# Two transformer layers with linear attention and mixture-of-experts feed-forward parts

A Trainium2 kernel in raw Bass, and a series of changes to it. Each change is traced through the code, then its result is given.

Layer 0 runs in passes `f0(b, ...)`, most of which mix the `pre` steps of a coming batch with the `res` steps of batch `b - 1`; at the end of the `res` steps the `gpsimd` engine scatters the normalised rows of `xn1` into the DRAM buffer `rows`, 128 rows to a page. The second phase works through 112 groups of four pages: `load_rows` brings a group into `xg`, the tensor, scalar and vector engines run the expert matrices on it, and `store_y` writes the group to `y_d`, from which `s_gather` later fetches each token's eight results. Both DRAM buffers are filled with zeros beforehand by `clear`, a DMA from the tile `zero`. Every engine has its own instruction stream, and only semaphores order them; `Seen` computes the counts that many of the waits need.

## The inputs

The reference program's inputs, by name, type and shape:

~~~text
L0_attn_x: float32 [8, 512, 128]
L0_attn_wq: float32 [128, 128]
L0_attn_wk: float32 [128, 128]
L0_attn_wv: float32 [128, 128]
L0_attn_wo: float32 [128, 128]
L0_ffn_Wg: float32 [8, 128]
L0_ffn_W1: float32 [8, 352, 128]
L0_ffn_W2: float32 [8, 128, 352]
L0_ffn_W3: float32 [8, 352, 128]
L1_attn_Wq: float32 [128, 128]
L1_attn_Wk: float32 [128, 128]
L1_attn_Wv: float32 [128, 128]
L1_attn_lambda_params: float32 [4]
L1_attn_g1: float32 [128]
L1_attn_g2: float32 [8]
L1_attn_g3: float32 [128]
L1_attn_W1: float32 [128, 128]
L1_attn_W2: float32 [128, 128]
L1_ffn_router_w: float32 [160, 128]
L1_ffn_expert_bias: float32 [160]
L1_ffn_w_gate: float32 [160, 64, 128]
L1_ffn_w_down: float32 [160, 128, 64]
L1_ffn_w_gate_shared: float32 [64, 128]
L1_ffn_w_down_shared: float32 [128, 64]
~~~

## The kernel

This version passes the check below. Parts that the changes do not touch are left out, as marked.

~~~python
import concourse.bass as bass
from concourse import mybir
from contextlib import ExitStack
import numpy as np
F32 = mybir.dt.float32
BF16 = mybir.dt.bfloat16
I32, U32 = mybir.dt.int32, mybir.dt.uint32
ALU = mybir.AluOpType
ACT = mybir.ActivationFunctionType
AX = mybir.AxisListType
P = 128
D = 128
NB = 8
L = 512
T = L // P
H = 16
HD = D // H
HA = HD + 1
E0, HID0 = 8, 352
U0 = E0 * HID0 // P
E1, INTER = 160, 64
TOPK1 = 8
LAG = 2
RH = 3
TILES = E1 + NB * L * TOPK1 // P
Q = 4
GROUPS = 2 * -(-TILES // (2 * Q * NB))
NG = GROUPS * NB
NJ = NG * Q
JB = -(-NJ // P)
MORE_PAGES = L * TOPK1 // P
FIRST_PAGES = E1 + MORE_PAGES
assert FIRST_PAGES + (NB - 1) * MORE_PAGES <= NJ and NJ % (NB - 1) == 0
LN_EPS = 1e-5
ATT_EPS = 1e-6
RMS_EPS = float(np.finfo(np.float32).eps)
LAMBDA_INIT = 0.8 - 0.6 * float(np.exp(-0.3 * 0))
SCALE1 = 1.0 / float(np.sqrt(D // 2))
PER_BATCH = dict(
    xn0_ready=1, xn0T_ps=1, xn0T_ready=1, lg0_ps=1, e0_in=1, e0_ready=1, cw0_ready=1, cw0T_ps=1, cw0T_ready=1,
    rot_ready=1, s_rot_ready=1,
    qkv0_ps=T, rope_ready=T, v0_ready=T, qk0_ready=T, qkT0_ps=T, qkT0_ready=T, qm_ready=T, sc_ps=4 * T, at_ready=4 * T,
    av_ps=T, o0_ready=T, state_read=T - 1, state_ready=T - 1, oT_ps=T, oT_ready=T, sT0_ps=1, sT0_ready=1,
    gT0_ready=1, pT0_ready=1, p0_ps=1, x1_ready=1, xn1_ready=1, xn1T_ps=1, xn1T_ready=1, lg1_ps=1,
    lg1a_ready=1, lg1b_ready=1, probs_ready=1, chosen_ready=1, rank_ps=1, ranka_read=1, rankb_read=1, run_ready=1,
# ... lines 46 to 48 left out
    a1T_ps=T, a1T_ready=1, h1_ps=1, gl_ready=1, o1_ps=1, s1_ready=1, sg_ps=1, sg_ready=1, sh_ps=1, sh_ready=1,
    xt_ps=GROUPS, xt_ready=GROUPS, gt_ps=GROUPS, gt_ready=GROUPS, ht_ps=GROUPS, ht_ready=GROUPS, y_ps=GROUPS, y_ready=GROUPS,
    idxc_ready=1, w8_ready=2 * T, sum_ready=2, g1_ready=2, out_ready=2, gathered_used=2 * T,
    rsq_in=3 + 0, rsq_ready=3 + 0, rsq1_in=2 * T, rsq1_ready=2 * T,
    x_loaded=16, xr_loaded=16, x1_stored=16, xn1T_stored=16, pp_stored=16, scattered=16 * T * TOPK1,
    xin_loaded=16, s1_stored=16, sh_stored=16, rows0_loaded=16 * GROUPS // 2,
    rows1_loaded=16 * GROUPS // 2, y_stored=16 * GROUPS,
    ppf_loaded=16 * 2 * T, x1f_loaded=32, s1f_loaded=32, shf_loaded=32, gath0=16 * TOPK1 * T, gath1=16 * TOPK1 * T,
    out_stored=32,
    dve_link=0, dve_link2=0, dve_link3=0, pool_link=1, pool_link3=2 * T,
)
LINKS = dict(dve_link=105, dve_link2=41, dve_link3=124)
class Seen:
    def __init__(self, sems):
        self.sems, self.count, self.reg, self.first = sems, {n: 0 for n in sems}, None, 0
        self.readers = {}
    def value(self, name, count):
        if self.reg is None:
            return count
        return (self.reg - self.first) * self.sems[name][1] + count
    def next(self, name, by=1):
        self.count[name] += by
        for names in self.readers.values():
            if name in names:
                names.remove(name)
        return self.sems[name][0], self.value(name, self.count[name])
    def lag(self, name, by):
        c = self.count[name] + 1 - by
        return None if c <= 0 and self.reg is None else (self.sems[name][0], self.value(name, c))
    def bank(self, bank):
        return [self.next(n) for n in list(self.readers.pop(bank, []))]
    def loop(self, reg, first):
        self.reg, self.first, self.entry = reg, first, dict(self.count)
    def loop_end(self, trips):
# ... lines 83 to 87 left out
STEPS = {0: ["res_silu"], 1: ["res_gate"], 3: ["res_T"], 4: ["res_add"], 6: ["res_norm"], 9: ["xn1_T", "res_r1"],
# ... lines 89 to 96 left out
RES = {"res_silu", "res_gate", "res_T", "res_add", "res_norm", "res_r1", "xn1_T", "xn1T_copy", "router1", "probs1",
# ... lines 98 to 107 left out
LATE = {("a1_T", T - 1), ("a1T_copy", 0), ("ffh1", 0), ("gelu1", 0), ("ffo1", 0), ("s1", 0)}
FIRST_END = NB // 2
ENDS = {0: [("load_pp", 0), ("load_pp", 1), ("weigh", 7), ("load_s1", 1), ("end_sum", 1)], 1: [("load_pp", 2), ("end_out", 1), "idxc"],
# ... lines 111 to 119 left out
LATE_END = {("weigh", 7), ("load_s1", 1), ("end_sum", 1), ("end_out", 1), ("store_out", 1)}
ENDING = {"load_pp", "load_rest", "load_s1", "gather", "weigh", "end_sum", "end_out", "store_out", "idxc"}
# ... lines 122 to 129 left out
def beside(table, u, want):
    for s in table.get(u, []):
        name, t = s if isinstance(s, tuple) else (s, 0)
        if kind(name, t) in want:
            yield name, t
def build(nc, a, out):
    ctx = ExitStack()
    with ctx:
        def sb(name, shape, dt=F32):
            return ctx.enter_context(nc.sbuf_tensor(name, shape, dt))
        def dram(name, shape, dt=F32):
            return nc.dram_tensor(name, shape, dt, kind="Internal").ap()
        w1_0, w3_0 = sb("w1_0", [P, U0 * P]), sb("w3_0", [P, U0 * P])
        w2_0 = sb("w2_0", [P, U0, D])
        wg_1 = sb("wg_1", [P, E1 * INTER])
        wd_1 = sb("wd_1", [P, E1 // 2 * D])
        wgs, wds = sb("wgs", [P, INTER]), sb("wds", [INTER, D])
        wqkv0, wo0, wr0 = sb("wqkv0", [P, 3 * D]), sb("wo0", [P, D]), sb("wr0", [P, E0])
        wqkv1, wf1, wf2, wr1 = sb("wqkv1", [P, 3 * D]), sb("wf1", [P, D]), sb("wf2", [P, D]), sb("wr1", [P, E1])
        bias1, g1c, g2r, g3r, lam = sb("bias1", [P, E1]), sb("g1c", [P, 1]), sb("g2r", [P, HD]), sb("g3r", [P, D]), sb("lam", [P, 4])
        ident, identb = sb("ident", [P, P]), sb("identb", [P, P], BF16)
        before, onesb = sb("before", [P, P], BF16), sb("onesb", [P, P], BF16)
        cosr, sinr = sb("cosr", [P, T, HD]), sb("sinr", [P, T, HD])
        causal, headm, blockd = sb("causal", [P, P]), sb("headm", [P, 4]), sb("blockd", [P, H * HA])
        sel0 = sb("sel0", [3 * E0, U0 * P], BF16)
        jcol, hid = sb("jcol", [P, JB]), sb("hid", [P, 1])
        zero = sb("zero", [P, D])
        neg_half, pause, ppause = sb("neg_half", [P, H]), sb("pause", [P, 1]), sb("ppause", [P, 1])
        xs, xn0, xn0Tn, xn0T = sb("xs", [P, T, D]), sb("xn0", [P, T, D]), sb("xn0Tn", [P, L]), sb("xn0T", [P, L])
        st, mv, rs = sb("st", [P, T, 6]), sb("mv", [P, T, 2]), sb("rs", [P, T])
        mx0, l0, e0, sm0 = sb("mx0", [P, T]), sb("l0", [P, T, E0]), sb("e0", [P, T, E0]), sb("sm0", [P, T])
        sc0, m80, sr0 = sb("sc0", [P, T, 14]), sb("m80", [P, T, 8]), sb("sr0", [P, T, 14])
        cwf0, cwr0, cwp0 = sb("cwf0", [P, T, E0]), sb("cwr0", [P, T, E0]), sb("cwp0", [P, T, 3, E0], BF16)
        cw0Tn, cw0T = sb("cw0Tn", [3 * E0, L], BF16), sb("cw0T", [3 * E0, L], BF16)
        rA, rB, rr, qk, vaug = sb("rA", [P, 2 * D]), sb("rB", [P, 2 * D]), sb("rr", [P, 2 * D]), sb("qk", [P, 2 * D]), sb("vaug", [P, H, HA])
        qkT, qm, att = sb("qkT", [P, 2 * P]), sb("qm", [P, 4, P]), sb("att", [P, 4, 4 * P])
        attf = att[:].rearrange("p g c -> p (g c)")
        dn, rc, o0, oT = sb("dn", [P, H]), sb("rc", [P, H]), sb("o0", [P, H, HD]), sb("oT", [P, L])
        state, stmp = sb("state", [P, H * HA]), sb("stmp", [P, H * HA])
        sT0n, sT0, gT, pT = sb("sT0n", [P, L]), sb("sT0", [P, L]), sb("gT", [P, L]), sb("pT", [P, L])
        hs, hw = sb("hs", [P, 2, L]), sb("hw", [P, RH, L])
        xr, x1n, xn1, xn1Tn = sb("xr", [P, T, D]), sb("x1n", [P, T, D]), sb("xn1", [P, T, D]), sb("xn1Tn", [P, L])
        ms1, r1, r1all, s8, s8all = sb("ms1", [P, T]), sb("r1", [P, T]), sb("r1all", [P, NB, T]), sb("s8", [P, T]), sb("s8all", [P, NB, T])
        pp = sb("pp", [P, 2, T, E1])
# ... lines 174 to 196 left out
        kv1, at1, sq1, ss1, rd1, a1 = sb("kv1", [P, HD, HD]), sb("at1", [P, H, HD]), sb("sq1", [P, H, HD]), sb("ss1", [P, H]), sb("rd1", [P, 1]), sb("a1", [P, H, HD])
        a1b, a1T, gl, s1b, sg, shb = xn1, oT, sT0, x1n, pT, xr
        idxc, s8c = sb("idxc", [P, 2, T * 8], U32), sb("s8c", [P, 2, T])
        xg = w1_0[:, 0:2 * Q * D].rearrange("p (r q d) -> p r q d", r=2, q=Q)
        h1d = w1_0[:, 2 * Q * D:3 * Q * D].rearrange("p (q s i) -> p q s i", q=Q, s=2)
        xgTt, hT, ys = xn0T, xn0Tn, hs
        y8 = w2f[:, 0:2048].rearrange("p (r k d) -> p r k d", r=2, k=8)
        terms = hw[:].rearrange("p a b -> p (a b)")[:, 0:TOPK1 * E1].rearrange("p (k e) -> p k e", e=E1)
        w8, g1 = sb("w8", [P, T, 8]), w1_0[:, 2048:2560]
        acc = w1_0[:, 1536:2048].rearrange("p (t d) -> p t d", t=T)
        x1f, s1f, shf, outs = (w3_0[:, i * T * D:(i + 1) * T * D].rearrange("p (t d) -> p t d", t=T) for i in range(4))
        rows = dram("rows", (NJ * P, D))
        y_d = dram("y_rows", (NG * Q * P, D))
        tab_d = dram("tile_table", (2, JB * P), I32)
        x1_d, s1_d, sh_d = dram("x1_d", (NB, P, T, D)), dram("s1_d", (NB, P, T, D)), dram("sh_d", (NB, P, T, D))
        xn1T_d, pp_d = dram("xn1T_d", (NB, P, L)), dram("pp_d", (NB, P, 2, T, E1))
        ps = {n: ctx.enter_context(nc.psum_tensor(n, [P, 512], F32)) for n in ("G0", "G1", "B", "V", "ACC", "U", "X0", "X1")}
        G, B, V = [ps["G0"], ps["G1"]], ps["B"], ps["V"]
        ACC, U, X0, X1 = ps["ACC"], ps["U"], ps["X0"], ps["X1"]
        sems = {n: (ctx.enter_context(nc.semaphore(n)), LINKS.get(n, per)) for n, per in PER_BATCH.items()}
        sem = {n: s for n, (s, _) in sems.items()}
        loaded = {n: ctx.enter_context(nc.semaphore(f"{n}_loaded")) for n in ("small", "f0", "w1", "zeros", "rest_zeros", "tab")}
        once = {n: ctx.enter_context(nc.semaphore(n)) for n in ("const_ready", "zero_ready", "coef_in", "coef_exp", "half_in", "half_ps",
                                                                "tab_ready", "tab_out", "half_ready", "phase2", "yst0", "yst1", "neg_ready")}
        small = [(wqkv0, "wqkv0"), (wr0, "wr0"), (ident, "ident"), (identb, "identb"), (cosr, "cosr"), (sinr, "sinr"),
                 (causal, "causal"), (headm, "headm"), (blockd, "blockd"), (wo0, "wo0"), (sel0, "sel0"),
                 (wqkv1, "wqkv1"), (wf1, "wf1"), (wf2, "wf2"), (wr1, "wr1"), (bias1, "bias1"), (g1c, "g1c"),
                 (g2r, "g2r"), (g3r, "g3r"), (lam, "lam"), (before, "before"), (onesb, "onesb"), (jcol, "jcol"), (hid, "hid")]
        x_v = a["x"].rearrange("(b t p) d -> b p t d", b=NB, p=P)
        out_v = out.rearrange("(b t p) d -> b p t d", b=NB, p=P)
        block = ctx.enter_context(nc.Block())
        def layer0(seen, fori, f0):
            f0(-1, False, {"pre"})
            f0(0, True, {"pre"})
            f0(1, True, {"res", "pre"})
            f0(2, True, {"res", "pre"})
            with fori(3, NB - 1) as g:
                seen.loop(g, 3)
                f0(g, True, {"res", "pre"})
                seen.loop_end(NB - 4)
            f0(NB - 1, True, {"res"})
            f0(NB, False, {"res"})
        def layer1_passes(seen, fori, f):
            f(0, {"pre"})
            with fori(1, FIRST_END) as b:
                seen.loop(b, 1)
                f(b, {"pre", "late"})
                seen.loop_end(FIRST_END - 1)
            f(FIRST_END, {"pre", "late", "end"})
            with fori(FIRST_END + 1, NB) as b:
                seen.loop(b, FIRST_END + 1)
                f(b, {"pre", "late", "end", "late_end"})
                seen.loop_end(NB - FIRST_END - 1)
        def ended(b, half):
            return (b - FIRST_END) * 2 + half
        def done(eng, name, n):
            if not (isinstance(n, int) and n < 0):
                eng.wait_ge(sem[name], n + 1)
        def settled(eng, seen, name, by=1):
            if seen.count[name]:
                eng.wait_ge(sem[name], seen.value(name, seen.count[name]))
            seen.next(name, by)
        @block.sync
        def _(sp):
            seen = Seen(sems)
            def load(dst, src, name):
                sp.dma_start(dst, src).then_inc(sem[name], 16)
            load(xs[:], x_v[0], "x_loaded")
            load(xr[:], x_v[0], "xr_loaded")
            for t, n in small:
                sp.dma_start(t[:], a[n]).then_inc(loaded["small"], 16)
            for t, n in ((w1_0, "w1_0"), (w3_0, "w3_0"), (w2_0, "w2_0")):
                sp.dma_start(t[:], a[n]).then_inc(loaded["f0"], 16)
            sp.wait_ge(once["zero_ready"], 1)
            def clear(pages_d, first, n, name):
                sp.dma_start(pages_d.rearrange("(j p) d -> p j d", p=P)[:, bass.ds(first, n), :], zero[:].unsqueeze(1).broadcast_to([P, n, D]))\
                    .then_inc(loaded[name], 16)
            clear(rows, 0, FIRST_PAGES, "zeros")
            used = FIRST_PAGES + (NB - 1) * MORE_PAGES
            clear(rows, used, NJ - used, "rest_zeros")
            for t, n in ((wg_1, "wg_1"), (wd_1, "wd_1"), (wgs, "wgs"), (wds, "wds")):
                sp.dma_start(t[:], a[n]).then_inc(loaded["w1"], 16)
            def f0(b, units, want, more_x=True):
                if "res" in want:
                    sp.wait_ge(*seen.next("x1_ready"))
                    load(x1_d[b - 1], x1n[:], "x1_stored")
                    if not (isinstance(b, int) and b >= NB):
                        load(xr[:], x_v[b], "xr_loaded")
                if "pre" in want:
                    sp.wait_ge(*seen.next("xn0_ready"))
                    if more_x:
                        load(xs[:], x_v[b + 2], "x_loaded")
                if "res" in want:
                    sp.wait_ge(*seen.next("xn1T_ready"))
                    load(xn1T_d[b - 1], xn1Tn[:], "xn1T_stored")
                    sp.wait_ge(*seen.next("places_ready"))
                    load(pp_d[b - 1], pp[:], "pp_stored")
                if units and "res" in want:
                    clear(rows, (b - 1) * MORE_PAGES + FIRST_PAGES, MORE_PAGES, "zeros")
                    clear(y_d, (b - 1) * (NJ // (NB - 1)), NJ // (NB - 1), "rest_zeros")
            f0(-1, False, {"pre"})
            f0(0, True, {"pre"})
            f0(1, True, {"res", "pre"})
            f0(2, True, {"res", "pre"})
            with sp.Fori(3, NB - 2) as g:
                seen.loop(g, 3)
                f0(g, True, {"res", "pre"})
                seen.loop_end(NB - 5)
            f0(NB - 2, True, {"res", "pre"}, more_x=False)
            f0(NB - 1, True, {"res"})
            f0(NB, False, {"res"})
            sp.wait_ge(once["tab_ready"], 1)
            sp.dma_start(tab_d.rearrange("f (k p) -> p f k", p=P), tabi[:], allow_slow_non_contiguous=True).then_inc(once["tab_out"], 16)
            sp.wait_ge(once["tab_out"], 16)
            for f in range(2):
                sp.dma_start(tabs[f], tab_d[f:f + 1, :]).then_inc(loaded["tab"], 16)
            sp.wait_ge(loaded["tab"], 32)
            sp.wait_ge(sem["scattered"], 16 * T * TOPK1 * NB)
            sp.wait_ge(loaded["zeros"], 16 * NB)
            sp.wait_ge(loaded["rest_zeros"], 16 * NB)
            sp.wait_ge(sem["x1_stored"], 16 * NB)
            sp.wait_ge(sem["xn1T_stored"], 16 * NB)
            sp.wait_ge(sem["pp_stored"], 16 * NB)
            rows_v = rows.rearrange("(g q p) d -> g p q d", q=Q, p=P)
            def load_rows(n, par):
                done(sp, "xt_ps", n - 2)
                load(xg[:, par, :, :], rows_v[n], f"rows{par}_loaded")
            y_v = y_d.rearrange("(g q p) d -> g p q d", q=Q, p=P)
            def store_y(n, par):
                done(sp, "y_ready", n)
                sp.dma_start(y_v[n], ys[:, par, :].rearrange("p (q d) -> p q d", q=Q)).then_inc(once[f"yst{par}"], 16)
            LAGY = 5
            def s_load_pp(i, b):
                if seen.count["ppf_loaded"] >= 16 * T:
                    sp.wait_ge(*seen.next("w8_ready"))
                seen.next("ppf_loaded", 16)
                load(pp[:, :, i % T, :], pp_d[ended(b, i // T)][:, :, i % T, :], "ppf_loaded")
            def s_load_rest(half, b):
                load(x1f, x1_d[ended(b, half)], "x1f_loaded")
                load(shf, sh_d[ended(b, half)], "shf_loaded")
            def s_load_s1(half, b):
                sp.wait_ge(sem["s1_stored"], (ended(b, half) + 1) * 16)
                load(s1f, s1_d[ended(b, half)], "s1f_loaded")
            def s_store_out(half, b):
                sp.wait_ge(*seen.next("out_ready"))
                load(out_v[ended(b, half)], outs, "out_stored")
            steps = {n[2:]: f for n, f in locals().items() if n.startswith("s_")}
            def ends(b, u, want):
                for name, i in beside(STEPS1, u, want):
                    if name in steps:
                        steps[name](i, b - 1 if (name, i) in LATE_END else b)
# ... lines 348 to 376 left out
        def _(pe):
            seen = Seen(sems)
            def reuse(bank):
                for s, v in seen.bank(bank):
                    pe.wait_ge(s, v)
# ... lines 382 to 505 left out
            def s_xg(t):
                pe.wait_ge(*seen.next("xg_ready"))
# ... lines 508 to 530 left out
            steps = {n[2:]: f for n, f in locals().items() if n.startswith("s_")}
            def others(table, u, want):
                for name, t in beside(table, u, want):
                    if name in steps:
                        steps[name](t)
            def f0(b, units, want):
                if isinstance(b, int) and b == 0:
                    pe.wait_ge(loaded["f0"], 48)
                if units:
                    pe.wait_ge(*seen.next("rot_ready"))
                for s in range(4 * (U0 + LAG)):
                    u, part = divmod(s, 4)
                    if units and u < U0 and part == 0:
                        free = seen.lag("g_ps", 2)
                        if free:
                            pe.wait_ge(sem["silu_ready"], free[1])
                        nc.tensor.matmul(G[u % 2][:, :], w1_0[:, u * P:(u + 1) * P], xn0T[:], start=True, stop=True).then_inc(sem["g_ps"], 1)
                        seen.next("g_ps")
                    if units and u < U0 and part == 1:
                        free = seen.lag("up_ps", 1)
                        if free:
                            pe.wait_ge(sem["hu_ready"], free[1])
                        nc.tensor.matmul(U[:, :], w3_0[:, u * P:(u + 1) * P], xn0T[:], start=True, stop=True).then_inc(sem["up_ps"], 1)
                        seen.next("up_ps")
                    if units and u < U0 and part == 2:
                        free = seen.lag("b_ps", 1)
                        if free:
                            pe.wait_ge(sem["hw_ready"], free[1])
                        nc.tensor.matmul(B[:, :], sel0[:, u * P:(u + 1) * P], cw0T[:], start=True, stop=True).then_inc(sem["b_ps"], 1)
                        seen.next("b_ps")
                    if units and u >= LAG and part == 3:
                        v = u - LAG
                        if v == 0:
                            reuse("ACC")
                        pe.wait_ge(*seen.next("hw_ready"))
                        nc.tensor.matmul(ACC[:, :], w2_0[:, v, :], hw[:, v % RH, :], start=(v == 0), stop=(v == U0 - 1))\
                            .then_inc(sem["acc_done" if v == U0 - 1 else "down_done"], 1)
                    others(STEPS, s, want)
                if units:
                    seen.readers["ACC"] = ["gT0_ready"]
            pe.wait_ge(loaded["small"], 16 * len(small))
            pe.wait_ge(once["const_ready"], 1)
            layer0(seen, pe.Fori, f0)
# ... lines 574 to 579 left out
            pe.wait_ge(once["half_ready"], 1)
            pe.wait_ge(loaded["w1"], 64)
            pe.wait_ge(loaded["tab"], 32)
            pe.wait_ge(once["phase2"], 1)
            def columns(field, n, high):
# ... lines 585 to 588 left out
            def group(n, b, u, stages):
                def has(k):
                    return k in stages and not (isinstance(b, int) and b == 0 and u < k)
                if has(0):
                    pe.wait_ge(sem[f"rows{u % 2}_loaded"], (b * (GROUPS // 2) + u // 2 + 1) * 16)
                    done(pe, "xt_ready", n - 1)
                    for q in range(Q):
                        last = nc.tensor.transpose(G[0][:, q * P:(q + 1) * P], xg[:, u % 2, q, :], ident[:])
                    last.then_inc(sem["xt_ps"], 1)
                if has(1):
                    done(pe, "xt_ready", n - 1)
                    done(pe, "gt_ready", n - 2)
                    at = columns(0, n - 1, (E1 - 1) * INTER)
                    for q in range(Q):
                        last = nc.tensor.matmul(B[:, q * INTER:(q + 1) * INTER], xgTt[:, q * P:(q + 1) * P],
                                                wg_1[:, bass.ds(at[q], INTER)], start=True, stop=True)
                    last.then_inc(sem["gt_ps"], 1)
                if has(2):
                    done(pe, "gt_ready", n - 2)
                    done(pe, "ht_ready", n - 3)
                    for q in range(Q):
                        last = nc.tensor.transpose(V[:, q * P:(q + 1) * P], h1d[:, q, :, :].rearrange("p a i -> p (a i)"), ident[:])
                    last.then_inc(sem["ht_ps"], 1)
                if has(3):
                    done(pe, "ht_ready", n - 3)
                    done(pe, "y_ready", n - 4)
                    at = columns(1, n - 3, (E1 // 2 - 1) * D)
                    for q in range(Q):
                        last = nc.tensor.matmul(ACC[:, q * P:(q + 1) * P], hT[:, q * P:(q + 1) * P],
                                                wd_1[:, bass.ds(at[q], D)], start=True, stop=True)
                    last.then_inc(sem["y_ps"], 1)
            def layer1(b, want):
                for u in range(GROUPS):
                    group(b * GROUPS + u, b, u, {0, 1, 2, 3})
                    others(STEPS1, u, want)
            layer1_passes(seen, pe.Fori, layer1)
            for k in range(1, 4):
                group(NG - 1 + k, NB, 10 ** 6, set(range(k, 4)))
            for last in ({"late"}, {"late_end"}):
                for u in range(GROUPS):
                    others(STEPS1, u, last)
        @block.scalar
        def _(act):
            seen = Seen(sems)
            def copy(dst, src, after, name):
                if after:
                    act.wait_ge(*seen.next(after))
                nc.scalar.activation(dst, src, ACT.Copy).then_inc(sem[name], 1)
            def s_xn0T_copy(t):
                settled(act, seen, "rot_ready")
                copy(xn0Tn[:], X0[:, :], "xn0T_ps", "xn0T_ready")
            def s_exp0(t):
                act.wait_ge(*seen.next("e0_in"))
                nc.scalar.activation(e0[:], l0[:], ACT.Exp).then_inc(sem["e0_ready"], 1)
            def s_cw0T_copy(t):
                copy(cw0Tn[:], X1[:, :].bitcast(BF16)[0:3 * E0, 0:L], "cw0T_ps", "cw0T_ready")
# ... lines 645 to 648 left out
            def s_qkT_copy(t):
                copy(qkT[:], X1[:, 0:2 * P], "qkT0_ps", "qkT0_ready")
            def s_oT_copy(t):
                copy(oT[:, t * P:(t + 1) * P], X1[:, 0:P], "oT_ps", "oT_ready")
            def s_s0(t):
                settled(act, seen, "s_rot_ready")
                copy(sT0n[:], X0[:, :], "sT0_ps", "sT0_ready")
            def s_res_silu(t):
                act.wait_ge(*seen.next("acc_done"))
                nc.scalar.activation(gT[:], ACC[:, :], ACT.Silu).then_inc(sem["gT0_ready"], 1)
            def s_xn1T_copy(t):
                settled(act, seen, "xn1T_stored", 16)
                copy(xn1Tn[:], X1[:, :], "xn1T_ps", "xn1T_ready")
# ... lines 662 to 670 left out
            def s_shared_up(t):
                act.wait_ge(*seen.next("sg_ps"))
                nc.scalar.activation(sg[0:INTER, :], U[0:INTER, :], ACT.Silu).then_inc(sem["sg_ready"], 1)
# ... lines 674 to 677 left out
            def s_a1T_copy(t):
                act.wait_ge(*seen.next("a1T_ps", T))
                nc.scalar.activation(a1T[:], X1[:, :], ACT.Copy).then_inc(sem["a1T_ready"], 1)
            def s_end_sum(half):
                act.wait_ge(*seen.next("sum_ready"))
                nc.scalar.activation(g1, acc.rearrange("p t d -> p (t d)"), ACT.Silu).then_inc(sem["g1_ready"], 1)
            def s_gelu1(t):
                act.wait_ge(*seen.next("h1_ps"))
                nc.scalar.activation(gl[:], U[:, :], ACT.Gelu).then_inc(sem["gl_ready"], 1)
            steps = {n[2:]: f for n, f in locals().items() if n.startswith("s_")}
            def others(table, u, want):
                for name, t in beside(table, u, want):
                    if name in steps:
                        steps[name](t)
            def f0(b, units, want):
                for s in range(4 * U0):
                    u, part = divmod(s, 4)
                    if units and part == (1 if s > 4 else 1):
                        act.wait_ge(*seen.next("g_ps"))
                        if u >= 2:
                            act.wait_ge(*seen.next("hw_ready"))
                        nc.scalar.activation(hs[:, u % 2, :], G[u % 2][:, :], ACT.Silu).then_inc(sem["silu_ready"], 1)
                    others(STEPS, s, want)
                if units:
                    seen.next("hw_ready", 2)
# ... lines 703 to 705 left out
            def group(n, b, u, stages):
                def has(k):
                    return k in stages and not (isinstance(b, int) and b == 0 and u < k)
                if has(0):
                    done(act, "xt_ps", n)
                    done(act, "gt_ps", n - 1)
                    nc.scalar.activation(xgTt[:], G[0][:, :], ACT.Copy).then_inc(sem["xt_ready"], 1)
                if has(1):
                    done(act, "gt_ps", n - 1)
                    done(act, "ht_ps", n - 2)
                    nc.scalar.activation(h1d[:], B[:, 0:Q * INTER].rearrange("p (q i) -> p q i", q=Q).unsqueeze(2)
                                         .broadcast_to([P, Q, 2, INTER]), ACT.Silu).then_inc(sem["gt_ready"], 1)
                if has(3):
                    done(act, "y_ps", n - 3)
                    par = (u - 3) % 2 if u < 10 ** 6 else (n - 3) % 2
                    if not (isinstance(b, int) and b == 0 and u < 5):
                        k = (b * (GROUPS // 2) + (u - 3) // 2) if u < 10 ** 6 else (n - 3) // 2
                        act.wait_ge(once[f"yst{par}"], k * 16)
                    nc.scalar.activation(ys[:, par, :], ACC[:, :], ACT.Copy).then_inc(sem["y_ready"], 1)
            def layer1(b, want):
                for u in range(GROUPS):
                    group(b * GROUPS + u, b, u, {0, 1, 3})
                    others(STEPS1, u, want)
# ... lines 729 to 736 left out
        def _(pool):
            seen = Seen(sems)
            def rsqrt(v, name="rsq"):
                pool.wait_ge(*seen.next(name + "_in"))
                nc.gpsimd.tensor_tensor(v, v, neg_half[:, 0:v.shape[1]], ALU.pow).then_inc(sem[name + "_ready"], 1)
            def waited(name):
                if seen.count[name]:
                    pool.wait_ge(sem[name], seen.value(name, seen.count[name]))
                seen.next(name)
                nc.gpsimd.tensor_tensor(ppause[:], neg_half[:, 0:1], neg_half[:, 0:1], ALU.mult).then_inc(sem[name], 1)
            def s_norm0a(t):
                rsqrt(rs[:])
            def s_res_add(t):
                rsqrt(rs[:])
            def s_res_norm(t):
                rsqrt(r1[:])
            def s_scatter(t):
                pool.wait_ge(*seen.next("idx_ready"))
                waited("pool_link")
                for t in range(T):
                    for k in range(TOPK1):
                        pool.indirect_dma_start(rows, bass.IndirectOffsetOnAxis(ap=idx[:, t * 8 + k:t * 8 + k + 1], axis=0), xn1[:, t, :], None)\
                            .then_inc(sem["scattered"], 16)
            step_of = [0]
            def s_gather(i):
                if i == 0:
                    pool.wait_ge(*seen.next("idxc_ready"))
                if i % T == 0:
                    groups = FIRST_PAGES // Q + ended(step_of[0], i // T) * (MORE_PAGES // Q)
                    for par in range(2):
                        pool.wait_ge(once[f"yst{par}"], groups * 8)
                c = seen.count["gathered_used"] - 1
                if c > 0 or seen.reg is not None:
                    pool.wait_ge(sem["gathered_used"], seen.value("gathered_used", c))
                seen.next("gathered_used")
                waited("pool_link3")
                t = i % T
                for k in range(TOPK1):
                    pool.indirect_dma_start(y8[:, i % 2, k, :], None, y_d, bass.IndirectOffsetOnAxis(
                        ap=idxc[:, i // T, t * 8 + k:t * 8 + k + 1], axis=0)).then_inc(sem[f"gath{i % 2}"], 16)
            def s_mix1a(t):
                rsqrt(ss1[:], "rsq1")
            def s_mix1b(t):
                rsqrt(rd1[:], "rsq1")
            steps = {n[2:]: f for n, f in locals().items() if n.startswith("s_")}
            def others(n, table, want, b=0):
                step_of[0] = b
                for u in range(n):
                    for name, t in beside(table, u, want):
                        if name in steps:
                            steps[name](t)
            nc.gpsimd.memset(zero[:], 0.0).then_inc(once["zero_ready"], 1)
            nc.gpsimd.memset(neg_half[:], -0.5).then_inc(once["neg_ready"], 1)
            pool.wait_ge(once["neg_ready"], 1)
            def f0(b, units, want):
                if "res" in want:
                    pool.wait_ge(loaded["zeros"], b * 16)
                others(4 * U0, STEPS, want)
            layer0(seen, pool.Fori, f0)
            pool.wait_ge(once["phase2"], 1)
            layer1_passes(seen, pool.Fori, lambda b, want: others(GROUPS, STEPS1, want, b))
        @block.vector
        def _(dve):
            seen = Seen(sems)
            LK = ["dve_link"]
            def link(ins):
                seen.next(LK[0])
                ins.then_inc(sem[LK[0]], 1)
                return ins
            def join():
                if seen.count[LK[0]]:
                    dve.wait_ge(sem[LK[0]], seen.value(LK[0], seen.count[LK[0]]))
            def join_alone():
                join()
                nc.vector.memset(pause[:], 0.0)
            def ask(ins, name="rsq"):
                ins.then_inc(sem[name + "_in"], 1)
                seen.next(name + "_in")
            def take(name="rsq"):
                dve.wait_ge(*seen.next(name + "_ready"))
# ... lines 817 to 837 left out
            def s_norm0a(t):
                dve.wait_ge(*seen.next("x_loaded", 16))
                norm_ask(xs)
            def s_norm0b(t):
                norm_take(xs, xn0, "xn0_ready")
            def s_exp0(t):
# ... lines 844 to 846 left out
                join()
                nc.vector.tensor_tensor(l0[:], lgt, mx0[:].unsqueeze(2).broadcast_to([P, T, E0]), ALU.subtract).then_inc(sem["e0_in"], 1)
            def s_topk0a(t):
                dve.wait_ge(*seen.next("e0_ready"))
# ... lines 851 to 886 left out
            def s_qkT_copy(t):
                dve.wait_ge(*seen.next("qkT0_ready"))
                nc.vector.tensor_tensor(qm[:], qkT[:, 0:P].unsqueeze(1).broadcast_to([P, 4, P]),
                                        headm[:].unsqueeze(2).broadcast_to([P, 4, P]), ALU.mult).then_inc(sem["qm_ready"], 1)
            def mask(g):
                dve.wait_ge(*seen.next("sc_ps"))
                nc.vector.tensor_tensor(att[:, g, :].rearrange("p (r i) -> p r i", r=4),
                                        (X0, X1)[g % 2][:, :].rearrange("p (r i) -> p r i", r=4),
                                        causal[:].unsqueeze(1).broadcast_to([P, 4, P]), ALU.mult).then_inc(sem["at_ready"], 1)
            def s_mask_a(t):
                mask(0)
                mask(1)
            def s_mask_b(t):
                mask(2)
                mask(3)
# ... lines 902 to 922 left out
            def s_res_add(t):
                dve.wait_ge(*seen.next("p0_ps"))
                dve.wait_ge(*seen.next("xr_loaded", 16))
                settled(dve, seen, "x1_stored", 16)
                nc.vector.tensor_tensor(x1n[:], xr[:], X0[:, :].rearrange("p (t d) -> p t d", t=T), ALU.add).then_inc(sem["x1_ready"], 1)
                dve.wait_ge(*seen.next("x1_ready"))
                norm_ask(x1n)
# ... lines 930 to 937 left out
            def s_res_r1(t):
                take()
                link(nc.vector.tensor_copy(r1all[:, bres[0], :], r1[:]))
            def s_probs1(t):
                dve.wait_ge(*seen.next("lg1_ps"))
                settled(dve, seen, "pp_stored", 16)
                for i, (bank, done_) in enumerate(((X0, "lg1a_ready"), (V, "lg1b_ready"))):
                    nc.vector.tensor_tensor(place[:, 2 * i:2 * i + 2, :], bank[:, 0:2 * E1].rearrange("p (t e) -> p t e", t=2),
                                            bias1[:].unsqueeze(1).broadcast_to([P, 2, E1]), ALU.add).then_inc(sem[done_], 1)
            def s_topk1a(t):
                dve.wait_ge(*seen.next("probs_ready"))
# ... lines 949 to 986 left out
            def s_place_b(t):
# ... lines 988 to 995 left out
                for i, (bank, done_) in enumerate(((X0, "ranka_read"), (X1, "rankb_read"))):
                    nc.vector.tensor_tensor(place[:, 2 * i:2 * i + 2, :], bank[:, 0:2 * E1].rearrange("p (t e) -> p t e", t=2),
                                            base[:].unsqueeze(1).broadcast_to([P, 2, E1]), ALU.add).then_inc(sem[done_], 1)
                dve.wait_ge(*seen.next("ranka_read"))
                dve.wait_ge(*seen.next("rankb_read"))
# ... lines 1001 to 1071 left out
            def s_idxc(t):
                link(nc.vector.tensor_copy(s8c[:], s8all[:, bass.ds(ended(bres[0], 0), 2), :]))
                nc.vector.tensor_copy(idxc[:], idxy[:, bass.ds(ended(bres[0], 0), 2), :]).then_inc(sem["idxc_ready"], 1)
            def s_weigh(i):
                t = i % T
# ... lines 1077 to 1085 left out
                dve.wait_ge(*seen.next("w8_ready"))
                dve.wait_ge(*seen.next(f"gath{i % 2}", 16 * TOPK1))
                y = y8[:, i % 2, :, :]
                link(nc.vector.tensor_tensor(y, y, w8[:, t, :].unsqueeze(2).broadcast_to([P, 8, D]), ALU.mult))
# ... lines 1090 to 1103 left out
            def settled_all(name):
                dve.wait_ge(*seen.next(name, T))
            def s_s1(t):
                dve.wait_ge(*seen.next("o1_ps"))
                settled(dve, seen, "s1_stored", 16)
                nc.vector.tensor_tensor(s1b[:], a1b[:], X0[:, :].rearrange("p (t d) -> p t d", t=T), ALU.add).then_inc(sem["s1_ready"], 1)
            steps = {n[2:]: f for n, f in locals().items() if n.startswith("s_")}
            def others(table, u, want):
                for name, t in beside(table, u, want):
                    if name in steps:
                        steps[name](t)
            def f0(b, units, want):
                bres[0] = b - 1
                if units:
                    dve.wait_ge(*seen.next("xn0T_ready"))
                    dve.wait_ge(*seen.next("cw0T_ready"))
                    settled(dve, seen, "acc_done")
                    link(nc.vector.tensor_copy(cw0T[:], cw0Tn[:]))
                    nc.vector.tensor_copy(xn0T[:], xn0Tn[:]).then_inc(sem["rot_ready"], 1)
                for s in range(4 * U0):
                    u, part = divmod(s, 4)
                    if units and part == 2:
                        dve.wait_ge(*seen.next("silu_ready"))
                        dve.wait_ge(*seen.next("up_ps"))
                        nc.vector.tensor_tensor(hs[:, u % 2, :], hs[:, u % 2, :], U[:, :], ALU.mult).then_inc(sem["hu_ready"], 1)
                        dve.wait_ge(*seen.next("hu_ready"))
                        dve.wait_ge(*seen.next("b_ps"))
                        if u >= RH:
                            dve.wait_ge(*seen.next("down_done"))
                        nc.vector.tensor_tensor(hw[:, u % RH, :], hs[:, u % 2, :], B[:, :], ALU.mult).then_inc(sem["hw_ready"], 1)
                    if units and s == 4:
                        dve.wait_ge(*seen.next("sT0_ready"))
                        if "res" in want:
                            dve.wait_ge(sem["pT0_ready"], seen.value("pT0_ready", seen.count["pT0_ready"] + 1))
                        nc.vector.tensor_copy(sT0[:], sT0n[:]).then_inc(sem["s_rot_ready"], 1)
                    others(STEPS, s, want)
                if "res" in want:
                    seen.next("pT0_ready")
                if units:
                    seen.next("down_done", RH - 1)
            dve.wait_ge(loaded["small"], 16 * len(small))
            nc.vector.memset(sc0[:], -1.0)
            nc.vector.memset(idxy[:], 0)
# ... lines 1147 to 1173 left out
            dve.wait_ge(once["half_ready"], 1)
            dve.wait_ge(sem["scattered"], 16 * T * TOPK1 * NB)
            dve.wait_ge(sem["x1_stored"], 16 * NB)
            dve.wait_ge(sem["xn1T_stored"], 16 * NB)
# ... lines 1178 to 1180 left out
            def group(n, b, u):
                if isinstance(b, int) and b == 0 and u < 2:
                    return
                done(dve, "ht_ps", n - 2)
                done(dve, "y_ps", n - 3)
                nc.vector.tensor_tensor(hT[:].rearrange("p (q r) -> p q r", q=Q), V[:, :].rearrange("p (q r) -> p q r", q=Q),
                                        half_of[:, bass.ds((n - 2) * Q, Q)].unsqueeze(2).broadcast_to([P, Q, P]), ALU.mult)\
                    .then_inc(sem["ht_ready"], 1)
# ... lines 1189 to 1202 left out
def kernel(**inputs):
# ... lines 1204 to 1212 left out
    def tiles(w, n):
        return w.reshape(n, P, D).transpose(1, 0, 2)
    def rows(v):
        return _np.broadcast_to(v.reshape(1, -1), (P, v.size))
    inv_freq = (f4(1.0) / _np.power(f4(10000.0), _np.arange(0, HD, 2, dtype=f4) / f4(HD), dtype=f4)).astype(f4)
# ... lines 1218 to 1222 left out
    sel0 = _np.tile((_np.arange(U0 * P)[None, :] // HID0 == _np.arange(E0)[:, None]), (3, 1))
# ... lines 1224 to 1259 left out
    for name, v in given.items():
        v = _np.ascontiguousarray(v)
        arrays[f"in_{name}"] = v
        aps[name] = nc.dram_tensor(f"in_{name}", v.shape, _mybir.dt.from_np(v.dtype), kind="ExternalInput").ap()
    out = nc.dram_tensor("out_dram", (NB * L, D), F32, kind="ExternalOutput").ap()
# ... lines 1265 to 1268 left out
~~~

## The check

Each version is built for the chip and then run in the instruction-level simulator with its race detector on. The run must end, and the outputs must be finite and agree with the reference within bounds. A version can fail by a data race (a PSUM bank conflict among them), a semaphore race, a deadlock, NaN or inf, wrong values, a read of memory that it has not written, or a refusal by the build. The simulator fills memory that was never written with NaN and refuses most reads of bytes that still belong to an earlier tile.

## Change 1, to the kernel above

~~~diff
--- before.py
+++ after.py
@@ -312,8 +312,7 @@
                 sp.dma_start(tabs[f], tab_d[f:f + 1, :]).then_inc(loaded["tab"], 16)
             sp.wait_ge(loaded["tab"], 32)
             sp.wait_ge(sem["scattered"], 16 * T * TOPK1 * NB)
-            sp.wait_ge(loaded["zeros"], 16 * NB)
-            sp.wait_ge(loaded["rest_zeros"], 16 * NB)
+            sp.wait_ge(loaded["zeros"], 32)
             sp.wait_ge(sem["x1_stored"], 16 * NB)
             sp.wait_ge(sem["xn1T_stored"], 16 * NB)
             sp.wait_ge(sem["pp_stored"], 16 * NB)
~~~

The change replaces the `sync` engine's two waits, for `16 * NB` on `loaded["zeros"]` and on `loaded["rest_zeros"]`, by one wait for 32 on `loaded["zeros"]`. Two things are to be checked: whether every `clear` of `rows` has landed before `load_rows` reads the pages it covers, and whether every `clear` of `y_d` has landed before `store_y` writes the same rows.

`clear` counts on `zeros` 1 + 7 = 8 times. The `gpsimd` engine runs `pool.wait_ge(loaded["zeros"], b * 16)` in each `res` pass, 128 in the pass `NB`, ahead of that pass's scatters. The kept wait for `16 * T * TOPK1 * NB` = 4096 on `scattered` needs those scatters, so all 128 counts are in before the wait for 32 is reached. Pages 416 to 447 of `rows` count on `rest_zeros`, but their clear is issued before seven later `zeros` clears on the same queue.

The `y_d` clears also count on `rest_zeros`, the last one at the end of pass 7. Pass 8 then issues `load(x1_d[b - 1], x1n[:], "x1_stored")`. That store and every clear have 128 partitions outermost, so each uses all 16 engines. The Trainium skill's page "DMA: Bandwidth & Descriptors" states that an engine's completion increment lands only after every earlier write from that engine. `sp.wait_ge(sem["x1_stored"], 16 * NB)` takes all increments of this last store, so every clear of `rows` and `y_d` has landed before `load_rows` and `store_y` begin.

Verdict: it passes the check.

Result: the version passed the check.

## Change 2, on top of change 1

~~~diff
--- before.py
+++ after.py
@@ -28,9 +28,6 @@
 NG = GROUPS * NB
 NJ = NG * Q
 JB = -(-NJ // P)
-MORE_PAGES = L * TOPK1 // P
-FIRST_PAGES = E1 + MORE_PAGES
-assert FIRST_PAGES + (NB - 1) * MORE_PAGES <= NJ and NJ % (NB - 1) == 0
 LN_EPS = 1e-5
 ATT_EPS = 1e-6
 RMS_EPS = float(np.finfo(np.float32).eps)
@@ -153,7 +150,6 @@
         causal, headm, blockd = sb("causal", [P, P]), sb("headm", [P, 4]), sb("blockd", [P, H * HA])
         sel0 = sb("sel0", [3 * E0, U0 * P], BF16)
         jcol, hid = sb("jcol", [P, JB]), sb("hid", [P, 1])
-        zero = sb("zero", [P, D])
         neg_half, pause, ppause = sb("neg_half", [P, H]), sb("pause", [P, 1]), sb("ppause", [P, 1])
         xs, xn0, xn0Tn, xn0T = sb("xs", [P, T, D]), sb("xn0", [P, T, D]), sb("xn0Tn", [P, L]), sb("xn0T", [P, L])
         st, mv, rs = sb("st", [P, T, 6]), sb("mv", [P, T, 2]), sb("rs", [P, T])
@@ -215,7 +211,7 @@
         ACC, U, X0, X1 = ps["ACC"], ps["U"], ps["X0"], ps["X1"]
         sems = {n: (ctx.enter_context(nc.semaphore(n)), LINKS.get(n, per)) for n, per in PER_BATCH.items()}
         sem = {n: s for n, (s, _) in sems.items()}
-        loaded = {n: ctx.enter_context(nc.semaphore(f"{n}_loaded")) for n in ("small", "f0", "w1", "zeros", "rest_zeros", "tab")}
+        loaded = {n: ctx.enter_context(nc.semaphore(f"{n}_loaded")) for n in ("small", "f0", "w1", "zeros", "tab")}
         once = {n: ctx.enter_context(nc.semaphore(n)) for n in ("const_ready", "zero_ready", "coef_in", "coef_exp", "half_in", "half_ps",
                                                                 "tab_ready", "tab_out", "half_ready", "phase2", "yst0", "yst1", "neg_ready")}
         small = [(wqkv0, "wqkv0"), (wr0, "wr0"), (ident, "ident"), (identb, "identb"), (cosr, "cosr"), (sinr, "sinr"),
@@ -268,12 +264,9 @@
             for t, n in ((w1_0, "w1_0"), (w3_0, "w3_0"), (w2_0, "w2_0")):
                 sp.dma_start(t[:], a[n]).then_inc(loaded["f0"], 16)
             sp.wait_ge(once["zero_ready"], 1)
-            def clear(pages_d, first, n, name):
-                sp.dma_start(pages_d.rearrange("(j p) d -> p j d", p=P)[:, bass.ds(first, n), :], zero[:].unsqueeze(1).broadcast_to([P, n, D]))\
-                    .then_inc(loaded[name], 16)
-            clear(rows, 0, FIRST_PAGES, "zeros")
-            used = FIRST_PAGES + (NB - 1) * MORE_PAGES
-            clear(rows, used, NJ - used, "rest_zeros")
+            for r_d in (rows, y_d):
+                sp.dma_start(r_d.rearrange("(p j r) d -> p j (r d)", p=P, r=T), x1n[:].rearrange("p t d -> p (t d)").unsqueeze(1).broadcast_to([P, NJ // T, L]))\
+                    .then_inc(loaded["zeros"], 16)
             for t, n in ((wg_1, "wg_1"), (wd_1, "wd_1"), (wgs, "wgs"), (wds, "wds")):
                 sp.dma_start(t[:], a[n]).then_inc(loaded["w1"], 16)
             def f0(b, units, want, more_x=True):
@@ -291,9 +284,6 @@
                     load(xn1T_d[b - 1], xn1Tn[:], "xn1T_stored")
                     sp.wait_ge(*seen.next("places_ready"))
                     load(pp_d[b - 1], pp[:], "pp_stored")
-                if units and "res" in want:
-                    clear(rows, (b - 1) * MORE_PAGES + FIRST_PAGES, MORE_PAGES, "zeros")
-                    clear(y_d, (b - 1) * (NJ // (NB - 1)), NJ // (NB - 1), "rest_zeros")
             f0(-1, False, {"pre"})
             f0(0, True, {"pre"})
             f0(1, True, {"res", "pre"})
@@ -761,7 +751,7 @@
                 if i == 0:
                     pool.wait_ge(*seen.next("idxc_ready"))
                 if i % T == 0:
-                    groups = FIRST_PAGES // Q + ended(step_of[0], i // T) * (MORE_PAGES // Q)
+                    groups = (E1 + L * TOPK1 // P) // Q + ended(step_of[0], i // T) * (L * TOPK1 // P // Q)
                     for par in range(2):
                         pool.wait_ge(once[f"yst{par}"], groups * 8)
                 c = seen.count["gathered_used"] - 1
@@ -784,12 +774,12 @@
                     for name, t in beside(table, u, want):
                         if name in steps:
                             steps[name](t)
-            nc.gpsimd.memset(zero[:], 0.0).then_inc(once["zero_ready"], 1)
+            nc.gpsimd.memset(x1n[:], 0.0).then_inc(once["zero_ready"], 1)
             nc.gpsimd.memset(neg_half[:], -0.5).then_inc(once["neg_ready"], 1)
             pool.wait_ge(once["neg_ready"], 1)
             def f0(b, units, want):
-                if "res" in want:
-                    pool.wait_ge(loaded["zeros"], b * 16)
+                if isinstance(b, int) and b == 1:
+                    pool.wait_ge(loaded["zeros"], 32)
                 others(4 * U0, STEPS, want)
             layer0(seen, pool.Fori, f0)
             pool.wait_ge(once["phase2"], 1)
@@ -1112,6 +1102,8 @@
                     if name in steps:
                         steps[name](t)
             def f0(b, units, want):
+                if isinstance(b, int) and b == 1:
+                    dve.wait_ge(loaded["zeros"], 32)
                 bres[0] = b - 1
                 if units:
                     dve.wait_ge(*seen.next("xn0T_ready"))
~~~

The change drops `zero` and the per-batch `clear` calls, and fills `rows` and `y_d` by two early DMAs from a zeroed `x1n`, with waits for 32 on `loaded["zeros"]`. Two things are to be checked: whether both DMAs have finished reading `x1n` before `s_res_add` first writes it, and whether they cover all of `rows` and `y_d` before `s_scatter` and `store_y` write there.

`x1n` is zeroed by the first `gpsimd` instruction, and `sp.wait_ge(once["zero_ready"], 1)` stands before the two DMAs that read it. Each DMA adds 16 to `zeros`, and nothing else does, so 32 means that every engine has finished both. `s_res_add` belongs to the `res` steps, which first run in `f0(1, True, {"res", "pre"})`. There the literal 1 satisfies `isinstance(b, int) and b == 1`, and the vector engine executes `dve.wait_ge(loaded["zeros"], 32)` before any step of the pass. The write of `x1n` in `s_res_add` therefore follows both reads, and neither DMA depends on the vector engine, so no circle arises.

`rows` and `y_d` each hold 448 * 128 = 57344 rows. The pattern `"(p j r) d -> p j (r d)"` spans 128 * 112 * 4 = 57344, with `NJ // T` = 112, so each fill covers its whole buffer. The `gpsimd` engine waits for 32 in the same pass ahead of `others(4 * U0, STEPS, want)`, which holds `s_scatter`. The `sync` engine waits for 32 before `load_rows` and `store_y`. Every padding row is zero and no fill lands on later data.

Verdict: it passes the check.

Result: the version passed the check.

## Change 3, on top of change 2

~~~diff
--- before.py
+++ after.py
@@ -779,7 +779,7 @@
             pool.wait_ge(once["neg_ready"], 1)
             def f0(b, units, want):
                 if isinstance(b, int) and b == 1:
-                    pool.wait_ge(loaded["zeros"], 32)
+                    pool.wait_ge(loaded["zeros"], 16)
                 others(4 * U0, STEPS, want)
             layer0(seen, pool.Fori, f0)
             pool.wait_ge(once["phase2"], 1)
~~~

The change lowers the `gpsimd` engine's wait on `loaded["zeros"]` in `f0` at `b == 1` from 32 to 16. Two things are to be checked: whether a wait for 16 on `loaded["zeros"]`, which two DMAs increment, has a definite meaning where it stands, and whether the fill of `rows` is ordered before the first `s_scatter` writes, by this wait or through `idx_ready`.

The fills of `rows` and `y_d` both add to `zeros`, one count from each of 16 engines. The Trainium skill's page "DMA: Bandwidth & Descriptors" warns that when two DMAs in flight share a semaphore, early completions of the later one fill the count of the earlier. A value of 16 can be eight engines through both fills while eight are still writing `rows`.

In `STEPS` the printed entries put `res_add` at 4 and no scatter up to 6, so on `gpsimd` `s_scatter` follows `s_res_add` within a pass. That step calls `rsqrt(rs[:])`, which waits on `rsq_in`. Passes -1 and 0 hold one `norm0a` each, so two counts come from them, and pass 1 needs a third. The vector engine's `ask` gives the third in its own pass 1, which opens with `dve.wait_ge(loaded["zeros"], 32)`. All 32 counts of both fills are in by then. The first scatter is issued after that, onto rows already filled, whether or not `idx_ready` adds to the order.

Verdict: it passes the check.

Result: the version passed the check.

## Change 4, to the kernel above

~~~diff
--- before.py
+++ after.py
@@ -215,7 +215,7 @@
         ACC, U, X0, X1 = ps["ACC"], ps["U"], ps["X0"], ps["X1"]
         sems = {n: (ctx.enter_context(nc.semaphore(n)), LINKS.get(n, per)) for n, per in PER_BATCH.items()}
         sem = {n: s for n, (s, _) in sems.items()}
-        loaded = {n: ctx.enter_context(nc.semaphore(f"{n}_loaded")) for n in ("small", "f0", "w1", "zeros", "rest_zeros", "tab")}
+        loaded = {n: ctx.enter_context(nc.semaphore(f"{n}_loaded")) for n in ("small", "f0", "w1", "zeros", "y_zeros", "tab")}
         once = {n: ctx.enter_context(nc.semaphore(n)) for n in ("const_ready", "zero_ready", "coef_in", "coef_exp", "half_in", "half_ps",
                                                                 "tab_ready", "tab_out", "half_ready", "phase2", "yst0", "yst1", "neg_ready")}
         small = [(wqkv0, "wqkv0"), (wr0, "wr0"), (ident, "ident"), (identb, "identb"), (cosr, "cosr"), (sinr, "sinr"),
@@ -272,8 +272,6 @@
                 sp.dma_start(pages_d.rearrange("(j p) d -> p j d", p=P)[:, bass.ds(first, n), :], zero[:].unsqueeze(1).broadcast_to([P, n, D]))\
                     .then_inc(loaded[name], 16)
             clear(rows, 0, FIRST_PAGES, "zeros")
-            used = FIRST_PAGES + (NB - 1) * MORE_PAGES
-            clear(rows, used, NJ - used, "rest_zeros")
             for t, n in ((wg_1, "wg_1"), (wd_1, "wd_1"), (wgs, "wgs"), (wds, "wds")):
                 sp.dma_start(t[:], a[n]).then_inc(loaded["w1"], 16)
             def f0(b, units, want, more_x=True):
@@ -293,7 +291,7 @@
                     load(pp_d[b - 1], pp[:], "pp_stored")
                 if units and "res" in want:
                     clear(rows, (b - 1) * MORE_PAGES + FIRST_PAGES, MORE_PAGES, "zeros")
-                    clear(y_d, (b - 1) * (NJ // (NB - 1)), NJ // (NB - 1), "rest_zeros")
+                    clear(y_d, (b - 1) * (NJ // (NB - 1)), NJ // (NB - 1), "y_zeros")
             f0(-1, False, {"pre"})
             f0(0, True, {"pre"})
             f0(1, True, {"res", "pre"})
@@ -313,7 +311,7 @@
             sp.wait_ge(loaded["tab"], 32)
             sp.wait_ge(sem["scattered"], 16 * T * TOPK1 * NB)
             sp.wait_ge(loaded["zeros"], 16 * NB)
-            sp.wait_ge(loaded["rest_zeros"], 16 * NB)
+            sp.wait_ge(loaded["y_zeros"], 16 * (NB - 1))
             sp.wait_ge(sem["x1_stored"], 16 * NB)
             sp.wait_ge(sem["xn1T_stored"], 16 * NB)
             sp.wait_ge(sem["pp_stored"], 16 * NB)
~~~

The change removes the `clear` of the pages of `rows` from `used` to `NJ`, and counts the clears of `y_d` on `y_zeros` with a wait for `16 * (NB - 1)`. Two things are to be checked: whether exactly `NB - 1` clears increment `y_zeros` before `store_y` begins, and whether every page of `rows` that `load_rows` reads has been written.

`clear(y_d, ...)` runs where `units and "res" in want` holds: passes 1, 2, the loop's 3 to 5, pass 6 and pass 7. `f0(NB, False, {"res"})` has no units. That gives seven DMAs and 7 * 16 = 112 counts on `y_zeros`, and `16 * (NB - 1)` is 112. The wait needs the full count and stands before `store_y`, so the `y_d` side holds.

The remaining clears of `rows` cover pages 0 to 191 and then seven times 32, ending at page 415. Scatters stay below page 416 too, since `TILES` = 160 + 256 = 416 bounds the pages that the tokens can occupy. Yet `NJ` is 448, and the tensor engine waits for `NG` = 112 groups of `Q` = 4 pages, each brought in by `load_rows`. Group 104 starts at page 104 * 4 = 416, and nothing has written any of its four pages. The simulator filled that memory with NaN, and the DMA from `rows_v[n]` reads it as a whole group. On a chip the output need not suffer: `s_gather` waits for at most 48 + 7 * 8 = 104 groups, which are the pages below 416.

Verdict: it produces NaN or inf.

Result: the version produced NaN or inf.

~~~text
NonfiniteError: rows has 65536 nan elements, 100%
~~~

## Change 5, on top of change 2

~~~diff
--- before.py
+++ after.py
@@ -302,7 +302,7 @@
                 sp.dma_start(tabs[f], tab_d[f:f + 1, :]).then_inc(loaded["tab"], 16)
             sp.wait_ge(loaded["tab"], 32)
             sp.wait_ge(sem["scattered"], 16 * T * TOPK1 * NB)
-            sp.wait_ge(loaded["zeros"], 32)
+            sp.wait_ge(loaded["zeros"], 16)
             sp.wait_ge(sem["x1_stored"], 16 * NB)
             sp.wait_ge(sem["xn1T_stored"], 16 * NB)
             sp.wait_ge(sem["pp_stored"], 16 * NB)
~~~

The change lowers the `sync` engine's wait on `loaded["zeros"]`, placed after its wait on `scattered`, from 32 to 16. Two things are to be checked: whether the full count of `scattered` implies that the fills of `rows` and `y_d` have both landed before `load_rows` and `store_y`, and whether a wait for 16 on the semaphore both fills increment is unambiguous at that point.

On `gpsimd`, `pool.wait_ge(loaded["zeros"], 32)` stands in `f0` at `b == 1`, ahead of `others(4 * U0, STEPS, want)`. `s_scatter` is one of the `res` steps, which run in passes 1 to 8, so every scatter is issued after that wait. Each pass issues `T * TOPK1` = 32 scatters of 16 counts, and eight passes make 4096. The `sync` engine's `sp.wait_ge(sem["scattered"], 16 * T * TOPK1 * NB)` asks for all 4096, so it opens only after `gpsimd` has seen 32 on `zeros`. The two fills add 16 each and nothing else adds, so 32 means that `rows` and `y_d` are both completely written. `load_rows` and `store_y` come later in the same `sync` stream.

The lowered wait follows the one on `scattered`. A count of 16 taken alone could mix completions of the two fills, since both increment the same semaphore. At this line the value is already 32, and no printed line lowers it. The wait therefore opens at once, no read or write depends on what 16 would mean, and both fills are settled before the second phase.

Verdict: it passes the check.

Result: the version passed the check.
